# A change to a kernel

A Trainium2 kernel in Tile. Each change is traced through the code before it is run; then its result is given, and at the end why.

## The inputs

The reference program's inputs, by name, type and shape:

~~~text
L0_attn_x: float32 [2, 1024, 128]
L0_attn_ln_scale: float32 [128]
L0_attn_ln_bias: float32 [128]
L0_attn_wq: float32 [128, 128]
L0_attn_wk: float32 [128, 128]
L0_attn_wv: float32 [128, 128]
L0_ffn_gate_W: float32 [128, 8]
L0_ffn_W1: float32 [8, 128, 64]
L0_ffn_b1: float32 [8, 64]
L0_ffn_W2: float32 [8, 64, 128]
L0_ffn_b2: float32 [8, 128]
L0_ffn_Ws1: float32 [128, 64]
L0_ffn_bs1: float32 [64]
L0_ffn_Ws2: float32 [64, 128]
L0_ffn_bs2: float32 [128]
L0_ffn_route_scale: float32 []
L1_attn_Wq: float32 [128, 1024]
L1_attn_Wk: float32 [128, 512]
L1_attn_Wv: float32 [128, 512]
L1_attn_Wo: float32 [1024, 128]
L1_ffn_scale: float32 [128]
L1_ffn_gate_w: float32 [16, 128]
L1_ffn_gate_b: float32 [16]
L1_ffn_mlp1_w: float32 [16, 256, 128]
L1_ffn_mlp1_b: float32 [16, 256]
L1_ffn_mlp2_w: float32 [16, 128, 128]
L1_ffn_mlp2_b: float32 [16, 128]
~~~

## The kernel

This version passes the check below. Parts that the changes do not touch are left out, as marked.

~~~python
import math
from collections import Counter, defaultdict
from itertools import islice
from contextlib import ExitStack
import concourse.bass as bass
import concourse.tile as tile
from concourse import mybir
from concourse.masks import make_identity
F32 = mybir.dt.float32
F32R = mybir.dt.float32r
I32 = mybir.dt.int32
AF = mybir.ActivationFunctionType
ALU = mybir.AluOpType
AX = mybir.AxisListType
PE = mybir.EngineType.PE
PSUM = bass.MemoryType.PSUM
DRAM = bass.MemoryType.DRAM
D = 128
B = 2
T = 1024
NCHUNK = 4
CH = 512
TPC = 4
ORDER = """
# ... lines 25 to 28 left out
APART = (3, 4, 6, 7, 12, 14, 15, 18, 21, 22, 24, 26, 27, 28, 29, 30, 31)
INV_SQRT_D = 1.0 / float(D) ** 0.5
def cols(t, w=128):
    return slice(t * w, (t + 1) * w)
def run(*gens):
    for g in gens:
        for _ in g:
            pass
class Side:
    def __init__(self, net=None):
        self.q = []
        self.net = net
    def add(self, gen):
        self.q.append(gen)
    def step(self, n=1):
        while n > 0 and self.q:
            with ExitStack() as ctx:
                if self.net is not None:
                    for ins in self.net.marks.values():
                        ctx.enter_context(self.net.tc.issue_after(ins.ins))
                if next(self.q[0], self) is self:
                    self.q.pop(0)
                else:
                    n -= 1
    def drain(self):
        while self.q:
            self.step()
class Net:
    def __init__(self, tc, aps):
        self.tc = tc
        self.nc = tc.nc
        self.a = aps
    def pool(self, ctx, name, bufs=1, space=None, side=None):
        kw = {} if space is None else {"space": space}
        if space is not DRAM:
            kw["reuse_waits"] = "tile"
        if side is not None:
            kw["side"] = side
        return ctx.enter_context(self.tc.tile_pool(name=name, bufs=bufs, **kw))
    def setup(self, ctx):
# ... lines 69 to 71 left out
        self.nx = Counter()
        self.psu = None
        self.early = True
        self.const = self.pool(ctx, "const")
        self.small = self.pool(ctx, "small", 4)
# ... lines 77 to 81 left out
        self.x = [self.const.tile([128, TPC, D], F32, name=f"x_{c}") for c in range(NCHUNK)]
# ... lines 83 to 86 left out
        self.ident = self.const.tile([128, 128], F32, name="ident")
        make_identity(nc, self.ident)
        ones = self.tok.tile([128, CH], F32, tag="xT", name="ones")
        nc.vector.memset(ones, 1.0)
        self.ones_r = self.const.tile([128, 128], F32R, name="ones_r")
        nc.vector.tensor_copy(self.ones_r, ones[:, 0:128])
        self.ones = ones
    def pt(self, shape, name):
        return self.pst.tile(shape, F32, tag="t", name=name)
    def rsqrt(self, v, n, name):
        nc = self.nc
        y = self.small.tile([128, n], F32, tag="rsy", name=f"rs_{name}")
        w = self.small.tile([128, n], F32, tag="rsw", name=f"rw_{name}")
        nc.vector.tensor_single_scalar(w.bitcast(I32), v.bitcast(I32), 1, ALU.logical_shift_right)
        nc.vector.tensor_scalar(y.bitcast(I32), w.bitcast(I32), -1.0, float(0x5F3759DF), ALU.mult, ALU.add)
        for _ in range(3):
            nc.vector.tensor_mul(w, y, y)
            nc.vector.scalar_tensor_tensor(w, w, -0.5, v, ALU.mult, ALU.mult)
            nc.vector.scalar_tensor_tensor(y, w, 1.5, y, ALU.add, ALU.mult)
        return y
    def stats(self, srcs, name):
        nc = self.nc
        n = len(srcs)
        st = self.small.tile([128, n, nc.vector.BN_STATS_DIM], F32, tag="bnst", name=f"bs_{name}")
        mv = self.small.tile([128, n, 2], F32, tag="bnmv", name=f"mv_{name}")
        for i, src in enumerate(srcs):
            nc.vector.bn_stats(st[:, i, :], src)
            nc.vector.bn_aggr(mv[:, i, :], st[:, i, :])
            if i % 2 == 1:
                yield
        return mv
    def layer_norm(self, dsts, srcs, name, mul=1.0, eps=1e-5):
# ... lines 119 to 121 left out
        v = self.small.tile([128, n], F32, tag="rsv", name=f"rv_{name}")
# ... lines 123 to 125 left out
        for i in range(n):
# ... lines 127 to 129 left out
            if i % 2 == 1:
                yield
    def split(self, dst, src, lo=None):
        nc = self.nc
        nc.scalar.copy(dst[0], src)
        (lo or nc.vector).tensor_sub(dst[1], src, dst[0].bitcast(F32))
    def mm3(self, out, lhs, rhs, start=True, stop=True):
        for i, (l, r) in enumerate(((0, 0), (0, 1), (1, 0))):
            self.nc.tensor.matmul(out, lhsT=lhs[l], rhs=rhs[r], start=start and i == 0, stop=stop and i == 2)
    def transposes(self, dst, src):
        for t in range(TPC):
            self.nc.tensor.transpose(dst[:, cols(t)], src[:, t, :], self.ident)
    def attn0(self, ctx, cb, side_plan):
        nc, a = self.nc, self.a
        NG = 4
        wp = self.pool(ctx, "a0w")
        self.hot_r = wp.tile([128, CH], F32R, name="hot_r")
        nc.vector.tensor_copy(self.hot_r, self.ones)
        big = [self.pool(cb, "a0b0", side="right"), self.pool(ctx, "a0b1")]
        wk = self.pool(ctx, "a0wk", 2)
        ptp = self.pool(ctx, "a0pt", 8)
        ps_s = self.ps_s = self.pool(ctx, "a0s", 2, PSUM)
        def weight(name):
            return [wp.tile([128, 128], F32, name=name)] + [
                wp.tile([128, 128], F32R, name=f"{name}{i}") for i in range(2)
            ]
        wq, wk_, wq0, wk0 = (weight(x) for x in ("wq", "wk", "wq0s", "wk0s"))
        wv = wp.tile([128, 128], F32, name="wv")
        lnT = wp.tile([128, 2], F32, name="lnT")
        hm = wp.tile([128, 5], F32, name="hmask")
        mexp = [wp.tile([128, TPC, 128], F32R, name=f"mexp{i}") for i in range(2)]
        id_r = [wp.tile([128, 128], F32R, name=f"id_r{i}") for i in range(2)]
        lnsb = wp.tile([128, 2, D], F32, name="lnsb")
# ... lines 163 to 173 left out
        KS = [big[b].tile([128, NG, T], F32R, name=f"KS_{b}") for b in range(B)]
        V = [[big[b].tile([128, 4, 16, 32], F32, name=f"V_{b}_{i}") for i in range(2)] for b in range(B)]
        scratch = {}
        for k, c in [(0, 0), (1, 0), (1, 1), (0, 1), (1, 2), (1, 3), (0, 2), (0, 3)]:
            scratch[c, k] = self.dram.tile([NG, 4, 32, CH], F32, tag="a0d", name=f"{'qk'[k]}d_{c}", bufs=8)
        for c, k in list(scratch)[:3]:
            nc.sync.dma_start(out=scratch[c, k][:, :, 24:32, :], in_=self.hot_r.bitcast(F32))
        for x in mexp:
            nc.gpsimd.tensor_scalar_mul(x, self.ones.rearrange("p (t r) -> p t r", t=TPC), 0.0)
        nc.gpsimd.tensor_copy(id_r[0], self.ident)
        nc.gpsimd.tensor_scalar_mul(id_r[1], self.ident, hm[:, 4:5])
        self.load_x(2)
        self.load_x(3)
# ... lines 187 to 194 left out
        def prep_ln(cs, act=()):
# ... lines 196 to 198 left out
            v = self.small.tile([128, n], F32, tag="rsv", name=f"rv_a0_{cs[0]}")
            nc.vector.tensor_scalar(v, mv[:, :, 1], 1.000001, 1e-11, ALU.mult, ALU.add)
            rs = self.rsqrt(v, n, f"a0_{cs[0]}")
            if act:
                nm = self.small.tile([128, n], F32, tag="rsn", name=f"rn_a0_{cs[0]}")
                nc.vector.scalar_tensor_tensor(nm, mv[:, :, 0], -1.0, rs, ALU.mult, ALU.mult)
            yield
            for i, c in enumerate(cs):
                xn = xns[c] = self.tok.tile([128, TPC, D], F32, tag="xn", name=f"xn0_{c}")
                for t in range(TPC):
                    k = i * TPC + t
                    if c in act:
                        nc.scalar.activation(
                            xn[:, t, :], src[k], AF.Identity, bias=nm[:, k : k + 1], scale=rs[:, k : k + 1]
                        )
                    else:
                        nc.vector.tensor_scalar(
                            xn[:, t, :], src[k], mv[:, k, 0:1], rs[:, k : k + 1], ALU.subtract, ALU.mult
# ... lines 217 to 219 left out
        def prep_x0(c):
            tp = self.pt([128, CH], f"tp0_{c}")
            self.transposes(tp, xns[c])
            xT = self.tok.tile([128, CH], F32, tag="xT", name=f"xT0_{c}")
            xh = [self.hl.tile([128, CH], F32R, tag=f"fh{k}", name=f"xT{k}_{c}", bufs=3) for k in range(2)]
            nc.scalar.activation(xh[0], tp, AF.Identity, bias=lnT[:, 1:2], scale=lnT[:, 0:1])
            nc.vector.tensor_scalar(xT, tp, lnT[:, 0:1], lnT[:, 1:2], ALU.mult, ALU.add)
            nc.vector.tensor_sub(xh[1], xT, xh[0].bitcast(F32))
            xTs[c] = (xT, xh)
            yield
        def prep_x(c, dve=False):
            tp = self.pt([128, CH], f"tp0_{c}")
            self.transposes(tp, xns[c])
            xT = self.tok.tile([128, CH], F32, tag="xT", name=f"xT0_{c}")
            if dve:
                nc.vector.tensor_scalar(xT, tp, lnT[:, 0:1], lnT[:, 1:2], ALU.mult, ALU.add)
            else:
                nc.scalar.activation(xT, tp, AF.Identity, bias=lnT[:, 1:2], scale=lnT[:, 0:1])
            yield
            xh = [self.hl.tile([128, CH], F32R, tag=f"fh{k}", name=f"xT{k}_{c}", bufs=3) for k in range(2)]
# ... lines 240 to 242 left out
        def prep_q(c):
            p = self.pt([128, CH], f"pq_{c}")
            self.mm3(p, wq[1:], xTs[c][1])
            hl = [wk.tile([128, CH], F32R, tag=f"hl{k}", name=f"q{k}_{c}") for k in range(2)]
            self.split(hl, p)
            store(hl, (0, 0, 1), c, 0)
            if c < 2:
                qload(c)
            yield
        def qload(c):
            if c > 0:
                QM[c] = wk.tile([128, NG, CH], F32R, tag="QM", name=f"QM_{c}")
            bands(QM[c], scratch[c, 0], 0 if c else 1)
        def banded(dst, w, c, k):
            p = self.pt([128, CH], f"pb{k}_{c}")
            self.mm3(p, w[1:], xTs[c][1])
            t = wk.tile([128, CH], F32R, tag="bt", name=f"bt{k}_{c}")
            nc.scalar.activation(t, p, AF.Identity, bias=hm[:, 2 * k + 1 : 2 * k + 2], scale=hm[:, 2 * k : 2 * k + 1])
            nc.vector.tensor_sub(dst, p, t.bitcast(F32))
        def store(hl, order, c, k):
            d = scratch[c, k]
            for i, w in enumerate(order):
                nc.sync.dma_start(out=d[:, :, 8 * i : 8 * i + 8, :], in_=hl[w].bitcast(F32))
            return d
        def bands(dst, d, g0):
            nc.sync.dma_start(out=dst[:, g0:].bitcast(F32), in_=d[g0:].rearrange("g j r t -> (j r) g t"))
        def prep_k(c):
            p = self.pt([128, CH], f"pk_{c}")
            self.mm3(p, wk_[1:], xTs[c][1])
            hl = [wk.tile([128, CH], F32R, tag=f"hl{k}", name=f"k{k}_{c}") for k in range(2)]
            self.split(hl, p)
            bands(KS[c // 2][:, :, cols(c % 2, CH)], store(hl, (0, 1, 0), c, 1), 1 if c < 2 else 0)
            yield
        def prep_v(c):
            xT = xTs[c][0]
            p = self.pt([128, CH], f"pv_{c}")
            for t in range(TPC):
                nc.tensor.matmul(p[:, cols(t)], lhsT=xT[:, cols(t)], rhs=wv, start=True, stop=True)
            (nc.scalar.copy if c < 2 else nc.vector.tensor_copy)(
                V[c // 2][c % 2][:, :, :, 0:8], p.rearrange("p (t h d) -> p t h d", t=4, h=16)
            )
            yield
        def prep_res(c):
            xn = xns[c]
            nc.gpsimd.tensor_mul(xn, xn, lnsb[:, 0:1, :].to_broadcast([128, TPC, D]))
            nc.gpsimd.tensor_add(xn, xn, lnsb[:, 1:2, :].to_broadcast([128, TPC, D]))
            nc.gpsimd.tensor_add(self.x[c], self.x[c], xn)
            yield
        def prep(cs):
            yield from prep_ln(cs)
            for c in cs:
                yield from prep_x(c)
            for c in cs:
                yield from prep_k(c)
            for c in cs:
                yield from prep_q(c)
            for c in cs:
                yield from prep_v(c)
                yield from prep_res(c)
        QM = {}
        mxs = {}
        sts = []
        QX = {}
        def s_unit(n, t, h, pr):
            c, g = groups[n]
            if n not in mxs:
                mxs[n] = self.small.tile([128, 2, 4, TPC], F32, tag="mx", name=f"mx_{n}", bufs=3)
            ps = ps_s.tile([128, 2, CH], F32, tag="s", name=f"s_{n}_{t}_{h}_{pr}")
            for k in range(2):
                r = slice(32 * (2 * pr + k), 32 * (2 * pr + k) + 24)
                with ExitStack() as ctx:
                    if len(sts) > 5:
                        ctx.enter_context(self.tc.issue_after(sts[-5].ins))
                    self.last_s = nc.tensor.matmul(
                        ps[:, k, :], lhsT=QM[c][r, g, cols(t)], rhs=KS[c // 2][r, g, cols(h, CH)], start=True, stop=True
                    )
                if k == 0:
                    yield
            self.marks["V"] = nc.vector.tensor_reduce(
                mxs[n][:, h, 2 * pr : 2 * pr + 2, t : t + 1], ps, AX.X, ALU.max, negate=True
            )
        def dense(ps, k):
            for _ in range(k):
                nc.tensor.matmul(ps, lhsT=self.ones_r, rhs=self.hot_r, start=True, stop=True)
        def s_finish(n):
            m = mxs.pop(n)
            x = mexp[n % 2]
            nc.vector.tensor_tensor(
                x.rearrange("p t (j r) -> p j t r", j=4)[:, :, :, 24], m[:, 0], m[:, 1], ALU.min
            )
            def row():
                c, g = groups[n]
                ps = self.pt([128, CH], f"qx_{n}")
                nc.tensor.matmul(ps, lhsT=id_r[1], rhs=QM[c][:, g, :], start=True, stop=False)
                for t in range(TPC):
                    nc.tensor.matmul(ps[:, cols(t)], lhsT=x[:, t, :], rhs=id_r[0], start=False, stop=t == 3)
                QX[n] = wk.tile([128, CH], F32R, tag="QX", name=f"QX_{n}", bufs=3)
                nc.scalar.copy(QX[n], ps)
            due[now[0] + 4].append(row)
        pairs = [None, None]
        sts.clear()
        def st_unit(n, kt, j, wide=False):
            c, g = groups[n]
            if j % 2 == 0:
                pairs[0] = ptp.tile([128, 2, CH], F32, tag="pt", name=f"pt_{n}_{kt}_{j}")
                pairs[1] = ps_s.tile([128, 2, CH], F32, tag="s", name=f"stw_{n}_{kt}_{j}") if wide else None
            e = pairs[0][:, j % 2, :]
            w = pairs[1]
            ps = self.pt([128, CH], f"st_{n}_{kt}_{j}") if w is None else w[:, j % 2, :]
            sts.append(
                nc.tensor.matmul(
                    ps, lhsT=KS[c // 2][32 * j : 32 * j + 25, g, cols(kt)], rhs=QX[n][32 * j : 32 * j + 25, :],
                    start=True, stop=True,
                )
            )
            if w is None:
                self.marks["A"] = nc.scalar.activation(e, ps, AF.Exp, scale=INV_SQRT_D)
            elif j % 2 == 1:
                self.marks["A"] = nc.scalar.activation(pairs[0], w, AF.Exp, scale=INV_SQRT_D)
            return e
        avs = {}
        def av_half(n, kt, i, es):
            c, g = groups[n]
            if (kt, i) == (0, 0):
                avs[n] = self.psy.tile([128, CH], F32, tag="y", name=f"av_{n}")
            q = cols(i, 256)
            def av(j):
                return nc.tensor.matmul(
                    avs[n][cols(j, 32), q], lhsT=V[c // 2][kt // 4][:, kt % 4, 4 * g + j, :], rhs=es[j][:, q],
                    start=kt == 0 and i == 0, stop=kt == 7 and i == 1, tile_position=(0, 32 * j),
                )
            if (kt, i) == (0, 0):
                dense(avs[n], BURST)
            first = av(3)
            with self.tc.issue_after(first.ins):
                for j in (2, 1, 0):
                    av(j)
        def av_finish(n):
            o = wk.tile([128, CH], F32, tag="avs", name=f"avs_{n}", bufs=1)
            nc.scalar.copy(o, avs.pop(n))
            due[now[0] + 5].append(lambda: av_add(n, o))
        def av_add(n, o):
            c, g = groups[n]
            tp = self.pt([128, CH], f"avt_{n}")
            for t in range(TPC):
                nc.tensor.transpose(tp[:, cols(t)], o[:, cols(t)], self.ident)
            tv = tp.rearrange("p (t h e) -> p t h e", t=4, h=4)
            rz = self.small.tile([128, TPC, 4], F32, tag="rz", name=f"rz_{n}")
            nc.vector.reciprocal(rz, tv[:, :, :, 8])
            ov = self.small.tile([128, TPC, 4, 8], F32, tag="ov", name=f"ov_{n}", bufs=2)
# ... lines 393 to 395 left out
                )
            self.nx[("a0", c)] += 1
            xs = self.x[c][:, :, cols(g, 32)]
            nc.gpsimd.tensor_add(xs, xs, ov.rearrange("p t h e -> p t (h e)"))
        groups = [(c, g) for c in range(NCHUNK) for g in range(NG)]
        s_stream = [(n, t, h, pr) for n in range(16) for t in range(TPC) for h in range(2) for pr in range(2)]
        t_stream = [(n, kt, j) for n in range(16) for kt in range(8) for j in range(4)]
        LEAD = 19
        W0 = 22
        BURST = 5
        NW = 6
        AVLAG = 4
        hot = self.psy.tile([128, CH], F32, tag="y", name="hot")
        for _ in range(W0):
            nc.tensor.matmul(hot, lhsT=self.ones_r, rhs=self.hot_r, start=True, stop=True)
        run(prep_ln((0, 1), act=(1,)))
        run(prep_x(0), prep_x(1, True))
        QM[0] = wk.tile([128, NG, CH], F32R, tag="QM", name="QM_0")
        banded(QM[0][:, 0, :], wq0, 0, 0)
        for c in range(2):
            banded(KS[0][:, 0, cols(c, CH)], wk0, c, 1)
        side = Side(self)
        for g in (prep_k(0), prep_k(1), prep_q(0), prep_v(0), prep_v(1)):
            side.add(g)
        def warm(k):
            with self.tc.issue_after(self.last_s.ins):
                dense(hot, k)
        def s_gen():
            for n, t, h, pr in s_stream:
                yield from s_unit(n, t, h, pr)
                if (t, h, pr) == (3, 1, 1):
                    s_finish(n)
                yield
        sg = s_gen()
        now = [0]
        due = defaultdict(list)
        def tick():
            for f in due.pop(now[0], ()):
                f()
            now[0] += 1
        at = defaultdict(list)
        for n in range(16):
            for i in range(16):
                at[32 * n + 3 + AVLAG + (2 * i + 2 if i < 8 else 2 * i)].append((n, i // 2, i % 2))
        with self.tc.manual_schedule(engines={PE}):
            for u in range(2 * LEAD):
                next(sg)
                if u % 4 == 3 or u == 1:
                    warm(3 if side.q else NW)
                    side.step()
                tick()
            side.drain()
            for g in (prep_q(1), prep_res(0), prep_res(1)):
                side.add(g)
            es = {}
            over = False
            plan = {16: lambda: prep((2, 3))}
            plan.update(side_plan)
            u = 0
            while at or due:
                if over and u % 4 == 0:
                    dense(self.pt([128, CH], f"hot_{u}"), 1)
                if u in (136, 264):
                    qload(u // 128 + 1)
                if u in plan:
                    side.add(plan[u]())
                if u % (4 if u < 160 else 10 if u < 300 else 6) == 2:
                    if side.q:
                        side.step()
                        if not over and (u >= 160 or 16 < u < 54):
                            dense(self.pt([128, CH], f"hot_{u}"), 2)
                if u == 160:
                    assert not side.q
                if u < 9 and u % 2 == 0:
                    warm(2)
                if u < len(t_stream):
                    es[t_stream[u]] = st_unit(*t_stream[u], over)
                over = next(sg, True) is True
                if over and u % 4 == 1:
                    at[u + 2] = at.pop(u, []) + at.pop(u + 2, [])
                for n, kt, i in at.pop(u, ()):
                    av_half(n, kt, i, [es[n, kt, j] for j in range(4)])
                    if (kt, i) == (7, 1):
                        due[now[0] + 1].append(lambda n=n: av_finish(n))
                        if n == 7:
                            cb.close()
                tick()
                u += 1
            side.drain()
    def topk(self, sc, k, E, name):
# ... lines 486 to 488 left out
        s1 = self.small.tile([128, n, 1], F32, tag="tk1", name=f"tk1_{name}")
        eq = self.small.tile([128, n, E], F32, tag="tk2", name=f"tk2_{name}")
        work = self.small.tile([128, n, E], F32, tag="tk3", name=f"tk3_{name}")
        sel = self.small.tile([128, n, E], F32, tag="tk4", name=f"tk4_{name}")
        first = self.small.tile([128, n, 1], F32, tag="tk5", name=f"tk5_{name}")
        for i in range(k):
            cur = sc if i == 0 else work
            m = first if i == 0 else s1
            nc.vector.tensor_reduce(m, cur, AX.X, ALU.max)
            nc.vector.tensor_tensor(eq, cur, m.to_broadcast([128, n, E]), ALU.is_equal)
# ... lines 499 to 503 left out
            if i == 0:
                nc.vector.tensor_copy(sel, eq)
            else:
                nc.vector.tensor_add(sel, sel, eq)
            yield
        return sel, first
    def normalise(self, w, E, name):
        nc = self.nc
        n = w.shape[1]
        s = self.small.tile([128, n, 1], F32, tag="nrm", name=f"nrm_{name}")
        nc.vector.tensor_reduce(s, w[:, :, 0:E], AX.X, ALU.add)
        nc.vector.reciprocal(s, s)
        nc.vector.tensor_mul(w[:, :, 0:E], w[:, :, 0:E], s.to_broadcast([128, n, E]))
    def ffn0_weights(self):
# ... lines 518 to 520 left out
        self.f0gw = wp.tile([128, 8], F32, name="f0gw")
        self.f0w1 = [wp.tile([128, 576], F32, name="f0w1")] + [wp.tile([128, 576], F32R, name=f"f0w1{i}") for i in range(2)]
        self.f0b1 = wp.tile([128, 5], F32, name="f0b1")
        self.f0w2 = wp.tile([128, 5, 128], F32, name="f0w2")
        self.f0b2 = wp.tile([9, 128], F32, name="f0b2")
        self.f0rs = wp.tile([128, 1], F32, name="f0rs")
        self.idx = self.const.tile([128, 16], F32, name="idx")
# ... lines 528 to 536 left out
    def ffn0_front(self, c):
        nc = self.nc
        E = 8
        assert self.nx[("a0", c)] == 4
        xl = self.tok.tile([128, TPC, D], F32, tag="xn", name=f"f0xl_{c}")
# ... lines 542 to 544 left out
        def pt(shape, name):
            if self.psu is not None:
                return self.psu.tile(shape, F32, tag="v", name=name, bufs=1)
            return self.pt(shape, name)
        tp = pt([128, CH], f"f0tp_{c}")
        self.transposes(tp, xl)
        xT = self.tok.tile([128, CH], F32, tag="xT", name=f"f0T_{c}")
        nc.scalar.copy(xT, tp)
        yield
        xh = [self.hl.tile([128, CH], F32R, tag=f"fh{k}", name=f"f0x{k}_{c}", bufs=3) for k in range(2)]
# ... lines 555 to 557 left out
        for t in range(TPC):
            nc.tensor.matmul(lg[:, t, :], lhsT=xT[:, cols(t)], rhs=self.f0gw, start=True, stop=True)
        sc = self.small.tile([128, TPC, E], F32, tag="f0sc", name=f"f0sc_{c}")
        nc.scalar.activation(sc, lg, AF.Exp, scale=-1.0)
        nc.vector.tensor_scalar(sc, sc, 1.0, None, ALU.add)
        nc.vector.reciprocal(sc, sc)
        nc.vector.tensor_scalar(sc, sc, self.f0rs, None, ALU.mult)
        yield
        sel, _ = yield from self.topk(sc, 2, E, f"f0_{c}")
        g = self.small.tile([128, TPC, E + 1], F32, tag="f0g", name=f"f0g_{c}")
# ... lines 568 to 573 left out
        gT = self.hl.tile([E + 1, CH], F32, tag="fgT", name=f"f0gT_{c}", bufs=3)
        nc.scalar.copy(gT, gp)
        gd = self.dram.tile([E, CH], F32, tag="f0gd", name=f"f0gd_{c}", bufs=4)
        nc.sync.dma_start(out=gd, in_=gT[0:E])
        self.f0st[c] = (xh, gT, gd)
        yield
    def ffn0_up(self, c):
        nc, wk = self.nc, self.f0k
        xh, gT, gd = self.f0st[c]
        gb = [wk.tile([128, CH], F32, tag="f0gb", name=f"f0gb_{c}_{f}", bufs=4) for f in range(4)]
        for e in range(8):
            nc.sync.dma_start(
                out=gb[e // 2][cols(e % 2, 64), :], in_=gd[e : e + 1, :].to_broadcast([64, CH])
            )
        hs = []
        for f in (4, 0, 1, 2, 3):
            m = 128 if f < 4 else 64
            if self.psu is None:
                p = self.pt([128, CH], f"f0p_{c}_{f}")
            else:
                p = self.psu.tile([128, CH], F32, tag="u", name=f"f0p_{c}_{f}", bufs=3)
            self.mm3(p[:m], [w[:, 128 * f : 128 * f + m] for w in self.f0w1[1:]], xh)
            h = wk.tile([128, CH], F32, tag="f0h", name=f"f0h_{c}_{f}", bufs=8)
            nc.scalar.activation(h[:m], p[:m], AF.Gelu, bias=self.f0b1[:m, f : f + 1])
            if f < 4:
                (nc.gpsimd if f in (0, 2) else nc.vector).tensor_mul(h, h, gb[f])
            hs.append((h, m, f))
            if self.early:
                yield
        self.f0st[c] = (gT, hs)
        yield
    def ffn0_down(self, c):
        nc = self.nc
        gT, hs = self.f0st.pop(c)
        whole = self.early
        if whole:
            y = self.psy.tile([128, TPC, D], F32, tag="y", name=f"f0y_{c}")
        for t in range(TPC):
            yt = y[:, t, :] if whole else self.pt([128, D], f"f0y_{c}_{t}")
            nc.tensor.matmul(yt, lhsT=gT[:, cols(t)], rhs=self.f0b2, start=True, stop=False)
            for h, m, f in hs:
                nc.tensor.matmul(yt, lhsT=h[:m, cols(t)], rhs=self.f0w2[:m, f, :], start=False, stop=(f == 3))
            if not whole:
                xt = self.x[c][:, t, :]
# ... lines 618 to 624 left out
    def attn1_weights(self, ctx):
# ... lines 626 to 628 left out
        self.cos = wp.tile([128, T], F32, name="cos")
        self.sin = wp.tile([128, T], F32, name="sin")
        self.cmask = wp.tile([128, 128], F32, name="cmask")
        self.bmask = wp.tile([4, 4, 1], F32, name="bmask")
        self.a1wq = [wp.tile([128, 1024], F32R, name=f"a1wq{i}") for i in range(2)]
        self.a1wk = [wp.tile([128, 512], F32R, name=f"a1wk{i}") for i in range(2)]
        self.a1wvo = [wp.tile([128, 4, 256], F32R, name=f"a1wvo{i}") for i in range(2)]
        for ws, nm, i in ((self.a1wk, "a1wk", 0), (self.a1wq, "a1wq", 0), (self.a1wq, "a1wq", 1)):
            raw = self.tok.tile([128, CH], F32, tag="xT", name=f"r_{nm}{i}")
            ld(out=raw, in_=a[nm][:, cols(i, CH)])
            yield
            self.split([w[:, cols(i, CH)] for w in ws], raw, nc.gpsimd)
            yield
        for kv in range(4):
            raw = self.tok.tile([128, CH], F32, tag="xT", name=f"r_wvo{kv}")
# ... lines 644 to 646 left out
            p = self.pt([128, 256], f"wvo_{kv}")
            nc.tensor.matmul(p, lhsT=raw[:, 0:128], rhs=raw[:, 128:384], start=True, stop=True)
            self.split([w[:, kv, :] for w in self.a1wvo], p)
            yield
# ... lines 651 to 655 left out
    def attn1_pools(self, ctx):
        self.a1x = self.pool(ctx, "a1x", 1, side="right")
        self.a1p = self.pool(ctx, "a1p", 2, side="right")
        self.a1r = self.pool(ctx, "a1r", 2, side="right")
        self.a1k = self.pool(ctx, "a1wkp", 2, side="right")
    def attn1_x(self, b):
        return [self.a1x.tile([128, 2, CH], F32R, tag=f"a1xT{k}", name=f"a1xT{k}_{b}") for k in range(2)]
    def attn1_front(self, b, xh, i):
# ... lines 664 to 666 left out
        xl = self.tok.tile([128, TPC, D], F32, tag="xn", name=f"a1xl_{c}")
# ... lines 668 to 675 left out
    def rope(self, dst, p, i, name):
        nc, wk = self.nc, self.a1r
        cs = cols(i, CH)
        A = wk.tile([128, CH], F32, tag="rA", name=f"rA_{name}", bufs=2)
        Bt = wk.tile([128, CH], F32, tag="rB", name=f"rB_{name}")
        nc.vector.tensor_mul(A, p, self.cos[:, cs])
        nc.vector.tensor_mul(Bt[0:64], p[64:128], self.sin[64:128, cs])
        nc.vector.tensor_mul(Bt[64:128], p[0:64], self.sin[0:64, cs])
        nc.gpsimd.tensor_add(A, A, Bt)
        nc.scalar.copy(dst[0], A)
        nc.gpsimd.tensor_sub(dst[1], A, dst[0].bitcast(F32))
    def attn1_proj(self, b, kv, xh):
        nc, pp = self.nc, self.a1p
        K = [pp.tile([128, T], F32R, tag=f"K{k}", name=f"K{k}_{b}_{kv}") for k in range(2)]
        Q = [pp.tile([128, 2, T], F32R, tag=f"Q{k}", name=f"Q{k}_{b}_{kv}") for k in range(2)]
        V = pp.tile([128, 8, 2, 129], F32, tag="V", name=f"V_{b}_{kv}")
        def gen():
            nc.gpsimd.memset(V[:, :, :, 128:129], 1.0)
            for i in range(2):
                assert (b, i) in self.fronts
                xi = [w[:, i, :] for w in xh]
                p = self.pt([128, CH], f"kp_{b}_{kv}_{i}")
                self.mm3(p, [w[:, cols(kv)] for w in self.a1wk], xi)
                self.rope([w[:, cols(i, CH)] for w in K], p, i, f"k_{b}_{kv}_{i}")
                yield
                for h in range(2):
                    hh = 2 * kv + h
                    p = self.pt([128, CH], f"qp_{b}_{hh}_{i}")
                    self.mm3(p, [w[:, cols(hh)] for w in self.a1wq], xi)
                    self.rope([w[:, h, cols(i, CH)] for w in Q], p, i, f"q_{b}_{hh}_{i}")
                    yield
                for j in range(2):
                    p = self.pt([128, 2, 256], f"vp_{b}_{kv}_{i}_{j}")
                    for u in range(2):
                        self.mm3(
                            p[:, u, :], [w[:, i, cols(2 * j + u)] for w in xh], [w[:, kv, :] for w in self.a1wvo]
                        )
                    k0 = 4 * i + 2 * j
                    nc.scalar.copy(V[:, k0 : k0 + 2, :, 0:128], p.rearrange("p u (h d) -> p u h d", h=2))
                    yield
        return (K, Q, V), gen()
    def rows_apart(self, b, kv, qc):
        return 16 * b + 4 * kv + qc in APART
    def attn1_s(self, kvt, b, kv, qc, res):
        nc, wk = self.nc, self.a1k
        K, Q, V = kvt
        m = self.small.tile([128, 4], F32, tag="a1m", name=f"m_{b}_{kv}_{qc}")
        for t in range(2):
            qt = 2 * qc + t
            n = (qt + 1) * 128
            for h in range(2):
                col = m[:, 2 * h + t : 2 * h + t + 1]
                ini = -3.0e38
                for k0 in range(0, n, CH):
                    k1 = min(n, k0 + CH)
                    s = self.a1s.tile([128, CH], F32, tag="s", name=f"s_{b}_{kv}_{h}_{qt}_{k0}")
                    with ExitStack() as ctx:
                        if len(self.sts1) > 4:
                            ctx.enter_context(self.tc.issue_after(self.sts1[-4].ins))
                        nc.tensor.matmul(
                            s[:, 0 : k1 - k0], lhsT=Q[0][:, h, cols(qt)], rhs=K[0][:, k0:k1], start=True, stop=True
                        )
                    w = min(n - 128, k1) - k0
                    if w > 0:
                        pm = self.small.tile([128, 1], F32, tag="pm", name=f"pm_{b}_{kv}_{h}_{qt}_{k0}")
# ... lines 741 to 749 left out
        tp = self.pt([4, 128], f"mt_{b}_{kv}_{qc}")
        nc.tensor.transpose(tp, m, self.ident)
        if self.rows_apart(b, kv, qc):
            mb = wk.tile([128, 4, 128], F32, tag="mr", name=f"mb_{b}_{kv}_{qc}", bufs=3)
            nc.scalar.copy(mb[0:4, 0, :], tp)
            md = self.dram.tile([4, 128], F32, tag="a1md", name=f"md_{b}_{kv}_{qc}", bufs=4)
            nc.sync.dma_start(out=md, in_=mb[0:4, 0, :])
# ... lines 757 to 760 left out
        r = wk.tile([4, 4, 128], F32R, tag="mr", name=f"mr_{b}_{kv}_{qc}", bufs=3)
# ... lines 762 to 764 left out
    def attn1_st(self, kvt, b, kv, qc, kt, mr):
        nc, wk = self.nc, self.a1k
        K, Q, V = kvt
        last = kt == 2 * qc + 1
        w = 128 if last else 256
        q0 = 2 * qc * 128 + 256 - w
        p = self.pt([128, 2, 256], f"st_{b}_{kv}_{qc}_{kt}")
        o = p[:, :, 256 - w :]
        apart = self.rows_apart(b, kv, qc)
        for i, (l, r) in enumerate(((0, 0), (0, 1), (1, 0))):
            k = nc.tensor.matmul(
                o, lhsT=K[l][:, cols(kt)], rhs=Q[r][:, :, q0 : q0 + w], start=i == 0, stop=apart and i == 2
            )
        self.sts1.append(k)
        self.marks["E"] = k
        mv = mr.rearrange("p (h t) q -> p h (t q)", h=2)[:, :, 256 - w :]
        if not apart:
            nc.tensor.matmul(o, lhsT=self.ones_r[0:4, :], rhs=mv, start=False, stop=True)
        e = wk.tile([128, 2, 256], F32, tag="pt", name=f"pt_{b}_{kv}_{qc}_{kt}", bufs=4)
        if apart:
# ... lines 785 to 787 left out
        self.marks["A"] = k
        if kt >= 2 * qc:
            d = e[:, :, cols(kt - 2 * qc)]
            nc.gpsimd.affine_select(d, d, [[0, 2], [1, 128]], ALU.is_ge, 0.0, base=0, channel_multiplier=-1)
        return e
    def attn1_av(self, kvt, b, kv, qc, kt, e, acc):
        nc = self.nc
        V = kvt[2]
        for t in range(2):
            qt = 2 * qc + t
            if kt > qt:
                continue
            if kt == 0:
                if t == 0:
                    o = self.a1o.tile([128, CH], F32, tag="o", name=f"o_{b}_{kv}_{qt}")
                else:
                    o = self.psy.tile([128, CH], F32, tag="y", name=f"o_{b}_{kv}_{qt}")
                acc[t] = o[:, 0:258].rearrange("p (h d) -> p h d", h=2)
            for h in range(2):
                nc.tensor.matmul(
                    acc[t][:, h, :], lhsT=e[:, h, cols(t)], rhs=V[:, kt, h, :],
                    start=(kt == 0 and h == 0), stop=(kt == qt and h == 1),
                )
            if kt == qt:
                self.nx[("a1", 2 * b + qt // 4)] += 1
                rz = self.small.tile([128, 2, 1], F32, tag="a1rz", name=f"rz_{b}_{kv}_{qt}")
                nc.vector.reciprocal(rz, acc[t][:, :, 128:129])
                xt = self.x[2 * b + qt // 4][:, qt % 4, :]
                w = self.a1k.tile([128, 2, 128], F32, tag="fin", name=f"w_{b}_{kv}_{qt}", bufs=1)
# ... lines 817 to 820 left out
    def attn1(self, first, first_gen, xh, side_plan):
# ... lines 822 to 829 left out
        def proj_stream():
            for bk in order:
                if bk == (0, 0):
                    g = first_gen
                    pdone[bk] = 5
                else:
                    if bk[1] == 0:
                        extra.drain()
# ... lines 838 to 842 left out
        def s_stream():
            for b, kv, qc in units:
                need = 5 if qc < 2 else 10
                while pdone.get((b, kv), 0) < need:
                    next(ps)
                yield from self.attn1_s(kvts[(b, kv)], b, kv, qc, mres)
        ps = proj_stream()
        next(ps)
        ss = s_stream()
        lead = 0
        lag = []
        step = 0
        for u, (b, kv, qc) in enumerate(units):
# ... lines 856 to 858 left out
            while (b, kv, qc) not in mres:
                next(ss)
                lead += 1
            mr = mres.pop((b, kv, qc))
            acc = {}
            for kt in range(2 * qc + 2):
                e = self.attn1_st(kvt, b, kv, qc, kt, mr)
                step += 1
                while lead < 13 + step * 28 // 20:
                    next(ss, None)
                    lead += 1
                k, r = divmod(max(step - 3, 0), 20)
                want = min(5, 2 * step) + 10 * k + (min(10, r * 10 // 12 + 1) if step >= 3 else 0)
                while sum(pdone.values()) - 5 < want:
                    if next(ps, 1) == 1:
                        break
                extra.step()
                lag.append((kvt, b, kv, qc, kt, e, acc))
                if len(lag) > 1:
                    self.attn1_av(*lag.pop(0))
        for args in lag:
            self.attn1_av(*args)
        extra.drain()
    def ffn1_weights(self):
        nc, a = self.nc, self.a
        wp = self.f1wp
        E = 16
        ld = nc.sync.dma_start
        self.f1w1 = [wp.tile([128, E, 128], F32R, name=f"f1w1{i}") for i in range(2)]
        self.f1w2 = [wp.tile([128, E, 128], F32R, name=f"f1w2{i}") for i in range(2)]
        self.f1gw = wp.tile([128, E], F32, name="f1gw")
        self.f1gb = wp.tile([128, E], F32, name="f1gb")
        self.f1b1 = wp.tile([128, E], F32, name="f1b1")
        self.f1b2 = wp.tile([E, 128], F32, name="f1b2")
        self.f1sc = wp.tile([128, 1], F32, name="f1sc")
# ... lines 894 to 898 left out
        for nm, ws in (("f1w1", self.f1w1), ("f1w2", self.f1w2)):
            for q in range(4):
                raw = self.tok.tile([128, CH], F32, tag="xT", name=f"{nm}r{q}").rearrange("p (e i) -> p e i", e=4)
                ld(out=raw, in_=a[nm][:, 4 * q : 4 * q + 4, :])
                h, l = [w[:, 4 * q : 4 * q + 4, :] for w in ws]
                if ws is self.f1w1:
                    self.split((h, l), raw, nc.gpsimd)
                else:
                    nc.scalar.mul(h, raw, 8.0)
                    nc.vector.scalar_tensor_tensor(l, raw, 8.0, h.bitcast(F32), ALU.mult, ALU.subtract)
# ... lines 909 to 911 left out
    def ffn1_front(self, c):
        nc = self.nc
        E = 16
# ... lines 915 to 917 left out
        v = self.small.tile([128, 2 * TPC], F32, tag="f1v", name=f"f1v_{c}")
        nc.vector.tensor_scalar(v[:, 0:TPC], mv[:, :, 1], 1e-5, None, ALU.add)
        nc.vector.scalar_tensor_tensor(v[:, TPC:], v[:, 0:TPC], 1e-5, mv[:, :, 1], ALU.mult, ALU.add)
        rs = self.rsqrt(v, 2 * TPC, f"f1_{c}")
        yield
        xl = self.tok.tile([128, TPC, D], F32, tag="xl", name=f"f1xl_{c}")
        tt = self.tok.tile([128, TPC, D], F32, tag="xn", name=f"f1tt_{c}")
# ... lines 925 to 933 left out
        xT = self.tok.tile([128, CH], F32, tag="xT", name=f"f1T_{c}")
        nc.scalar.mul(xT, tp, self.f1sc)
        yield
        xh = [self.hl.tile([128, CH], F32R, tag=f"fh{k}", name=f"f1x{k}_{c}", bufs=3) for k in range(2)]
# ... lines 938 to 940 left out
        for t in range(TPC):
            nc.tensor.matmul(lg[:, t, :], lhsT=xT[:, cols(t)], rhs=self.f1gw, start=True, stop=True)
        g = self.small.tile([128, TPC, E], F32, tag="f1g", name=f"f1g_{c}")
        nc.vector.tensor_add(g, lg, self.f1gb.unsqueeze(1).to_broadcast([128, TPC, E]))
# ... lines 945 to 953 left out
        gT = self.hl.tile([E, CH], F32, tag="fgT", name=f"f1gT_{c}", bufs=3)
        nc.scalar.copy(gT, gp)
        gd = self.dram.tile([E, CH], F32, tag="f1gd", name=f"f1gd_{c}", bufs=4)
        nc.sync.dma_start(out=gd, in_=gT)
        self.f1st[c] = (xh, gT, gd)
        yield
    def ffn1_back(self, c, wk, pu, out):
        nc = self.nc
        E = 16
        LAG, PO = 7, (1, 3)
        F7 = 7.0 / (1.0 + math.exp(-1.702 * 7.0))
        xh, gT, gd = self.f1st.pop(c)
        gbs = []
        def bcast(e):
            gb = wk.tile([128, CH], F32, tag="f1gb", name=f"f1gb_{c}_{e}", bufs=8)
            nc.sync.dma_start(out=gb, in_=gd[e : e + 1, :].to_broadcast([128, CH]))
            gbs.append(gb)
        for e in range(4):
            bcast(e)
        y = self.psy.tile([128, CH], F32, tag="y", name=f"f1y_{c}")
        nc.tensor.matmul(y, lhsT=self.f1b2, rhs=gT, start=True, stop=False)
        hs = []
        for e in range(E + LAG):
            if e + 4 < E:
                bcast(e + 4)
            if e < E:
                p = pu.tile([128, CH], F32, tag="u", name=f"f1p_{c}_{e}")
                self.mm3(p, [w[:, e, :] for w in self.f1w1], xh)
                f = wk.tile([128, CH], F32, tag="f", name=f"f1f_{c}_{e}", bufs=5)
                nc.scalar.activation(f, p, AF.Gelu_apprx_sigmoid, bias=self.f1b1[:, e : e + 1])
                nc.vector.scalar_tensor_tensor(f, f, F7, gbs[e], ALU.min, ALU.mult)
                hs.append(f)
            d = e - 1
            if 0 <= d < E:
                fs = [wk.tile([128, CH], F32R, tag=f"fs{k}", name=f"f1s{k}_{c}_{d}", bufs=8) for k in range(2)]
                self.split(fs, hs[d], nc.gpsimd if d % 5 in PO else nc.vector)
                hs[d] = fs
            d = e - LAG
            if d >= 0:
                self.mm3(y, [w[:, d, :] for w in self.f1w2], hs[d], start=False, stop=d == E - 1)
            yield
        yT = wk.tile([128, CH], F32, tag="f1yT", name=f"f1yT_{c}")
        nc.scalar.copy(yT, y)
        yield
        tp = self.pt([128, TPC, D], f"f1ytp_{c}")
        for t in range(TPC):
            nc.tensor.transpose(tp[:, t, :], yT[:, cols(t)], self.ident)
        res = self.tok.tile([128, TPC, D], F32, tag="xl", name=f"res_{c}")
        nc.vector.tensor_add(res, self.x[c], tp)
        nc.sync.dma_start(out=out[c], in_=res)
        yield
def interleave(main, *sides, ratio=1):
    s = Side()
    for g in sides:
        s.add(g)
    for _ in main:
        s.step(ratio)
    s.drain()
def held(net, gen):
    while True:
        with ExitStack() as ctx:
            for ins in net.marks.values():
                ctx.enter_context(net.tc.issue_after(ins.ins))
            if next(gen, gen) is gen:
                return
        yield
def later(gen, n):
    for _ in range(n):
        yield
    yield from gen
# ... lines 1024 to 1026 left out
    def dump():
        for c in range(NCHUNK):
            tc.nc.sync.dma_start(out=out[c], in_=n.x[c])
# ... lines 1030 to 1071 left out
                def front1():
                    xh[1] = n.attn1_x(1)
                    yield from n.attn1_front(1, xh[1], 0)
                    yield from n.attn1_front(1, xh[1], 1)
                def weights1():
                    cr.close()
                    n.f1wp = n.pool(c2, "f1w")
                    yield from n.ffn1_weights()
# ... lines 1080 to 1141 left out
def kernel(**inputs):
# ... lines 1143 to 1148 left out
    for k, v in arrays.items():
        aps[k] = nc.dram_tensor(f"in_{k}", v.shape, mybir.dt.from_np(v.dtype), kind="ExternalInput").ap()
    aps["out"] = nc.dram_tensor("out_0", (B * T, D), F32, kind="ExternalOutput").ap()
# ... lines 1152 to 1156 left out
~~~

## The check

Each version is built for the chip and then run in the instruction-level simulator with its race detector on. The run must end, and the outputs must be finite and agree with the reference within bounds. A version can fail by a data race, a semaphore race, a deadlock, NaN or inf, wrong values, a read of memory that it has not written, or a refusal by the build. The simulator fills memory that was never written with NaN and refuses most reads of bytes that still belong to an earlier tile. Tile gives a tile its slot at its first write; tiles of one tag take their slots in the order in which the code first writes them, while other ready work may be reordered; a deadlock over slots is found when the kernel is built. The race detector takes semaphore waits and drains, with what follows from them, as order. Queue order serves between TensorE's matmuls and transposes, except in the row-tile case below; on another engine it does not order a compute instruction's write after an earlier compute instruction's read, whatever the distance. It also counts as data races, when nothing orders them, two engines on one PSUM bank and 32-partition quadrant, reads included; two matmuls from different row tiles of one tiling mode into one bank and quadrant; and two Pool instructions in which different Q7 cores both read or both write the same 16 partitions, the cores being counted from each operand's start partition. A wait on an engine's compute instruction covers its earlier compute instructions. Most reads of SBUF or PSUM bytes last written under another tensor's name are refused, padding included.

## Change 1, to the kernel above

~~~diff
--- before.py
+++ after.py
@@ -324,54 +324,55 @@
         def dense(ps, k):
             for _ in range(k):
                 nc.tensor.matmul(ps, lhsT=self.ones_r, rhs=self.hot_r, start=True, stop=True)
-        def s_finish(n):
-            m = mxs.pop(n)
+        def s_finish(n, v):
+            m = mxs[n] if v == 0 else mxs.pop(n)
             x = mexp[n % 2]
+            ts = slice(2 * v, 2 * v + 2)
             nc.vector.tensor_tensor(
-                x.rearrange("p t (j r) -> p j t r", j=4)[:, :, :, 24], m[:, 0], m[:, 1], ALU.min
+                x.rearrange("p t (j r) -> p j t r", j=4)[:, :, ts, 24], m[:, 0, :, ts], m[:, 1, :, ts], ALU.min
             )
             def row():
                 c, g = groups[n]
-                ps = self.pt([128, CH], f"qx_{n}")
-                nc.tensor.matmul(ps, lhsT=id_r[1], rhs=QM[c][:, g, :], start=True, stop=False)
-                for t in range(TPC):
-                    nc.tensor.matmul(ps[:, cols(t)], lhsT=x[:, t, :], rhs=id_r[0], start=False, stop=t == 3)
-                QX[n] = wk.tile([128, CH], F32R, tag="QX", name=f"QX_{n}", bufs=3)
-                nc.scalar.copy(QX[n], ps)
+                ps = self.pt([128, 256], f"qx_{n}_{v}")
+                nc.tensor.matmul(ps, lhsT=id_r[1], rhs=QM[c][:, g, cols(v, 256)], start=True, stop=False)
+                for t in range(2):
+                    nc.tensor.matmul(ps[:, cols(t)], lhsT=x[:, 2 * v + t, :], rhs=id_r[0], start=False, stop=t == 1)
+                QX[n, v] = wk.tile([128, 256], F32R, tag="QX", name=f"QX_{n}_{v}", bufs=4)
+                nc.scalar.copy(QX[n, v], ps)
             due[now[0] + 4].append(row)
         pairs = [None, None]
         sts.clear()
-        def st_unit(n, kt, j, wide=False):
+        def st_unit(n, v, kt, pr, wide=False):
             c, g = groups[n]
-            if j % 2 == 0:
-                pairs[0] = ptp.tile([128, 2, CH], F32, tag="pt", name=f"pt_{n}_{kt}_{j}")
-                pairs[1] = ps_s.tile([128, 2, CH], F32, tag="s", name=f"stw_{n}_{kt}_{j}") if wide else None
-            e = pairs[0][:, j % 2, :]
+            if pr == 0:
+                pairs[0] = ptp.tile([128, 2, CH], F32, tag="pt", name=f"pt_{n}_{v}_{kt}")
+                pairs[1] = ps_s.tile([128, 2, CH], F32, tag="s", name=f"stw_{n}_{v}_{kt}") if wide else None
+            e = pairs[0][:, pr, :]
             w = pairs[1]
-            ps = self.pt([128, CH], f"st_{n}_{kt}_{j}") if w is None else w[:, j % 2, :]
-            sts.append(
-                nc.tensor.matmul(
-                    ps, lhsT=KS[c // 2][32 * j : 32 * j + 25, g, cols(kt)], rhs=QX[n][32 * j : 32 * j + 25, :],
-                    start=True, stop=True,
+            ps = self.pt([128, CH], f"st_{n}_{v}_{kt}_{pr}") if w is None else w[:, pr, :]
+            for k in range(2):
+                r = slice(64 * pr + 32 * k, 64 * pr + 32 * k + 25)
+                mm = nc.tensor.matmul(
+                    ps[:, cols(k, 256)], lhsT=KS[c // 2][r, g, cols(kt)], rhs=QX[n, v][r, :], start=True, stop=True
                 )
-            )
+            sts.append(mm)
             if w is None:
                 self.marks["A"] = nc.scalar.activation(e, ps, AF.Exp, scale=INV_SQRT_D)
-            elif j % 2 == 1:
+            elif pr == 1:
                 self.marks["A"] = nc.scalar.activation(pairs[0], w, AF.Exp, scale=INV_SQRT_D)
             return e
         avs = {}
-        def av_half(n, kt, i, es):
+        def av_half(n, v, kt, es):
             c, g = groups[n]
-            if (kt, i) == (0, 0):
+            begin = (v, kt) == (0, 0)
+            if begin:
                 avs[n] = self.psy.tile([128, CH], F32, tag="y", name=f"av_{n}")
-            q = cols(i, 256)
             def av(j):
                 return nc.tensor.matmul(
-                    avs[n][cols(j, 32), q], lhsT=V[c // 2][kt // 4][:, kt % 4, 4 * g + j, :], rhs=es[j][:, q],
-                    start=kt == 0 and i == 0, stop=kt == 7 and i == 1, tile_position=(0, 32 * j),
+                    avs[n][cols(j, 32), cols(v, 256)], lhsT=V[c // 2][kt // 4][:, kt % 4, 4 * g + j, :],
+                    rhs=es[j // 2][:, cols(j % 2, 256)], start=begin, stop=(v, kt) == (1, 7), tile_position=(0, 32 * j),
                 )
-            if (kt, i) == (0, 0):
+            if begin:
                 dense(avs[n], BURST)
             first = av(3)
             with self.tc.issue_after(first.ins):
@@ -399,12 +400,12 @@
             nc.gpsimd.tensor_add(xs, xs, ov.rearrange("p t h e -> p t (h e)"))
         groups = [(c, g) for c in range(NCHUNK) for g in range(NG)]
         s_stream = [(n, t, h, pr) for n in range(16) for t in range(TPC) for h in range(2) for pr in range(2)]
-        t_stream = [(n, kt, j) for n in range(16) for kt in range(8) for j in range(4)]
-        LEAD = 19
+        t_stream = [(n, v, kt, pr) for n in range(16) for v in range(2) for kt in range(8) for pr in range(2)]
+        LEAD = 11
         W0 = 22
         BURST = 5
         NW = 6
-        AVLAG = 4
+        AVLAG = 2
         hot = self.psy.tile([128, CH], F32, tag="y", name="hot")
         for _ in range(W0):
             nc.tensor.matmul(hot, lhsT=self.ones_r, rhs=self.hot_r, start=True, stop=True)
@@ -423,8 +424,8 @@
         def s_gen():
             for n, t, h, pr in s_stream:
                 yield from s_unit(n, t, h, pr)
-                if (t, h, pr) == (3, 1, 1):
-                    s_finish(n)
+                if t % 2 == 1 and (h, pr) == (1, 1):
+                    s_finish(n, t // 2)
                 yield
         sg = s_gen()
         now = [0]
@@ -436,7 +437,7 @@
         at = defaultdict(list)
         for n in range(16):
             for i in range(16):
-                at[32 * n + 3 + AVLAG + (2 * i + 2 if i < 8 else 2 * i)].append((n, i // 2, i % 2))
+                at[32 * n + 3 + AVLAG + (2 * i + 2 if i < 8 else 2 * i)].append((n, i // 8, i % 8))
         with self.tc.manual_schedule(engines={PE}):
             for u in range(2 * LEAD):
                 next(sg)
@@ -466,16 +467,16 @@
                             dense(self.pt([128, CH], f"hot_{u}"), 2)
                 if u == 160:
                     assert not side.q
-                if u < 9 and u % 2 == 0:
+                if u < 7 and u % 2 == 0:
                     warm(2)
                 if u < len(t_stream):
                     es[t_stream[u]] = st_unit(*t_stream[u], over)
                 over = next(sg, True) is True
                 if over and u % 4 == 1:
                     at[u + 2] = at.pop(u, []) + at.pop(u + 2, [])
-                for n, kt, i in at.pop(u, ()):
-                    av_half(n, kt, i, [es[n, kt, j] for j in range(4)])
-                    if (kt, i) == (7, 1):
+                for n, v, kt in at.pop(u, ()):
+                    av_half(n, v, kt, [es[n, v, kt, pr] for pr in range(2)])
+                    if (v, kt) == (1, 7):
                         due[now[0] + 1].append(lambda n=n: av_finish(n))
                         if n == 7:
                             cb.close()
~~~

### Trace

1. Hunks in order.
- `s_finish(n, v)`: the min is taken over two query tiles `ts`; `mxs[n]` is popped only at v == 1; writes column 24 of each 32-band of `mexp[n % 2]`. `row()` uses a [128, 256] PSUM tile of tag "t" and writes `QX[n, v]`, [128, 256] F32R, tag "QX", bufs 4 (was [128, 512], bufs 3).
- `st_unit(n, v, kt, pr)`: two matmuls per unit, rows `64*pr + 32*k` onward, outputs `ps[:, cols(k, 256)]` of one [128, 512] fp32 PSUM tile; one Exp per unit.
- `av_half(n, v, kt)`: writes `avs[n][cols(j, 32), cols(v, 256)]`, reads `es[j // 2][:, cols(j % 2, 256)]`; start at (0, 0), stop at (1, 7).
- `t_stream` becomes (n, v, kt, pr); LEAD 19 to 11; AVLAG 4 to 2.
- `s_gen` calls `s_finish` after t = 1 and t = 3.
- `at` holds (n, i // 8, i % 8).
- `warm(2)` for u < 7; the main loop unpacks the new tuples.

2. Is `QX[n, v]` built before `st_unit` names it? Each s unit costs two `next(sg)` calls: one yield after k == 0, one in `s_gen`. A group has 16 units, 32 calls. `s_finish(0, 0)` follows unit 7 (t=1, h=1, pr=1), reached in call 16, lead trip u = 15 with now = 15, so `row` is due at 19. The lead loop runs 22 trips, so the tick of trip 19 emits it, before main u = 0 reads `QX[0, 0]`. In the main loop now = 22 + u, and trip u makes call 23 + u. `s_finish(0, 1)` is call 32, u = 9, now = 31, due 35, emitted at u = 13; `t_stream[16]` is the first (0, 1) unit. For n = 1, v = 0: call 48, u = 25, row at u = 29, needed at u = 32. In general each row comes three trips early. Last: call 512, u = 489, row at 493, needed at 496. The dictionary keys exist in time.

3. Are the min and the row correct? At v == 0 the reduces for t = 0, 1, both h and both pr, have written `mxs[n][:, h, 2pr:2pr+2, t]`, exactly what `m[:, 0, :, ts]` and `m[:, 1, :, ts]` read. Shapes agree: [128, 4, 2] on all three operands. `row` reads `x[:, 2v + t, :]`, whose column 24 was just written and whose other columns were zeroed by `tensor_scalar_mul(x, ..., 0.0)`. The first matmul, `start=True`, covers all 256 columns; the two others add onto its halves. One group per tile, padded to a bank. The four "QX" slots hold two groups; `QX[n, 0]` is last read at u = 32n + 15, long before `QX[n+2, 0]` at u = 32n + 61. These places hold.

4. Do the AV steps find their inputs? `at` key for v = 0, kt: 32n + 5 + 2kt + 2; the exps are emitted at 32n + 2kt and +1. For v = 1, i = 8 + kt: key 32n + 21 + 2kt, exps at 32n + 16 + 2kt and +1. Keys collide at 32n + 21, i = 7 appended before i = 8, so order is kept. Head j = 2pr + k sits at `es[pr][:, cols(k, 256)]`, matching `es[j // 2][:, cols(j % 2, 256)]`. For accumulation: `dense(avs[n], BURST)` writes the whole bank; at (0, 0) each `av(j)` with start clears the bits of its own quadrant; v = 1, kt = 0 has no start, finds columns 256 to 511 clear and overwrites. The Trainium skill, "PSUM — Partial Sum Buffer", describes this idiom for groups on disjoint columns. The four `av(j)` all contract over 128 rows and differ only in column tile. The sums come out right.

5. Does the prep arrive in time with the shorter lead? Lead steps of `side` happen at u = 1, 3, 7, 11, 15, 19; each generator has one yield, so `prep_k(0)` is emitted at u = 1 and the rest follow, then `side.drain()`. Group 0 uses the banded `QM[0][:, 0]` and `KS[0][:, 0]`, emitted before the loop. Group 1 starts at call 33, main u = 10, after the drain. Group 4 starts at call 129, u = 106; `prep_q(1)` steps at u = 2. Group 8 starts at call 257, u = 234, after `qload(2)` at 136 and the assert at 160; group 12 at u = 362, after `qload(3)` at 264. Lines of `setup`, `prep_ln` and `side_plan` are left out. The printed order gives every read a writer first.

6. Do the two matmuls of `st_unit` collide? First trip, u = 0, (0, 0, 0, 0), `over` false, so `ps = self.pt([128, CH], ...)`: 512 fp32 = 2 KiB per partition, one bank.
- k = 0: `r = slice(0, 25)`, `lhsT=KS[0][0:25, 0, cols(0)]`, `rhs=QX[0, 0][0:25, :]`, output `ps[:, 0:256]`, bytes 0 to 1023.
- k = 1: `r = slice(32, 57)`, output `ps[:, 256:512]`, bytes 1024 to 2047 of the same bank.
Both have 128 output partitions, all four quadrants. The Trainium skill, "TensorE: Matmul & The Clock Gate", says the row tile position follows the operands' start partition, so these are row tiles 0 and 32 of one mode (25 rows in a 32-row tile), and such matmuls run concurrently. For pr = 1 the tiles are 64 and 96, same picture.

7. What orders k = 0 before k = 1? Nothing stands between them in `for k in range(2)`. Both write disjoint columns and share no read-after-write; they get only TensorE queue order. The check accepts queue order except across row tiles of one tiling mode, and counts two matmuls from different such row tiles into one bank and quadrant, when nothing orders them, as a data race. The Trainium skill, "PSUM — Partial Sum Buffer", states that different row tiles may not access one bank at once and that software must synchronise them. In the old code each row tile j wrote its own `self.pt` tile, and in the wide case `w[:, j % 2, :]`, separate banks; `s_unit` likewise gives k its own bank through `ps[:, k, :]`. The change packs two row tiles into one bank on every unit, wide ones included. The second `start=True` clearing bits is harmless here, since nothing accumulates.

8. Space and slots. QX shrinks from 6 KiB to 4 KiB per partition. `ptp` still takes one tile per two trips; the longest hold is 7 trips, about four of 8 slots. PSUM use is unchanged. Neither a refusal nor a slot deadlock appears in the printed lines.

9. Weighing. Indices, accumulation and timing are consistent. The one fault found is certain on every schedule: the first `st_unit`, at main u = 0, issues row tiles 0 and 32 into one bank with no wait. The forecast is a data race reported there, ahead of any value error.

Verdict before the run: it fails with a data race (chance of passing: 6 in 100).

### Result

The version failed with a data race.

~~~text
PsumBankConflict: PSUM bank conflict (core 0): PE WRITE(st_0_0_0_0_438) and the earlier PE WRITE(st_0_0_0_0_438) both use PSUM bank 1, partitions 0-31, and nothing orders them: the earlier instruction is PE instruction #102 and engine PE is only synchronized with PE instructions through #97. PSUM collision: two Tensor Engine matmuls from different row tiles (stationary operands at SBUF partitions 0 and 32, tiling mode 32x128) write the same PSUM bank quadrant (partitions 0-127 and 0-127) without ordering. The PE array runs different row tiles of one tiling mode concurrently; on trn2 this is NRT error 1004 (PSUM_COLLISION) at 4 or more fp32 columns per matmul and silently wrong sums at 1-2 columns.
Prior Instruction I-439 :  PE Matmult wait:S[Activation_49]>=21 out=[dt.float32@st_0_0_0_0_438_set:[[512, 128], [1, 256]]] in=[dt.float32r@QX_0_0_429_set:[[256, 25], [1, 256]], dt.float32r@KS_0_149_set:[[4096, 25], [1, 128]]] start_tensor_calc=True stop_tensor_calc=True tile_size=(32, 128) tile_position=(0, 0) 
Current Instruction I-440 :  PE Matmult out=[dt.float32@st_0_0_0_0_438_set+256:[[512, 128], [1, 256]]] in=[dt.float32r@QX_0_0_429_set+8192:[[256, 25], [1, 256]], dt.float32r@KS_0_149_set+131072:[[4096, 25], [1, 128]]] start_tensor_calc=True stop_tensor_calc=True tile_size=(32, 128) tile_position=(32, 0)  update:S[PE_49]+=4
~~~

## Trying a fix

Step 7 found it: I-439 and I-440 are k = 0 and k = 1 of the first `st_unit`, row tiles 0 and 32 in bank 1 through `ps[:, cols(k, 256)]`. Each bank needs one row tile; its two halves can take two key tiles of one head.

~~~diff
--- before.py
+++ after.py
@@ -343,21 +343,21 @@
         pairs = [None, None]
         sts.clear()
-        def st_unit(n, v, kt, pr, wide=False):
+        def st_unit(n, v, kp, j, wide=False):
             c, g = groups[n]
-            if pr == 0:
-                pairs[0] = ptp.tile([128, 2, CH], F32, tag="pt", name=f"pt_{n}_{v}_{kt}")
-                pairs[1] = ps_s.tile([128, 2, CH], F32, tag="s", name=f"stw_{n}_{v}_{kt}") if wide else None
-            e = pairs[0][:, pr, :]
+            if j % 2 == 0:
+                pairs[0] = ptp.tile([128, 2, CH], F32, tag="pt", name=f"pt_{n}_{v}_{kp}_{j}")
+                pairs[1] = ps_s.tile([128, 2, CH], F32, tag="s", name=f"stw_{n}_{v}_{kp}_{j}") if wide else None
+            e = pairs[0][:, j % 2, :]
             w = pairs[1]
-            ps = self.pt([128, CH], f"st_{n}_{v}_{kt}_{pr}") if w is None else w[:, pr, :]
+            ps = self.pt([128, CH], f"st_{n}_{v}_{kp}_{j}") if w is None else w[:, j % 2, :]
+            r = slice(32 * j, 32 * j + 25)
             for k in range(2):
-                r = slice(64 * pr + 32 * k, 64 * pr + 32 * k + 25)
                 mm = nc.tensor.matmul(
-                    ps[:, cols(k, 256)], lhsT=KS[c // 2][r, g, cols(kt)], rhs=QX[n, v][r, :], start=True, stop=True
+                    ps[:, cols(k, 256)], lhsT=KS[c // 2][r, g, cols(2 * kp + k)], rhs=QX[n, v][r, :], start=True, stop=True
                 )
             sts.append(mm)
             if w is None:
                 self.marks["A"] = nc.scalar.activation(e, ps, AF.Exp, scale=INV_SQRT_D)
-            elif pr == 1:
+            elif j % 2 == 1:
                 self.marks["A"] = nc.scalar.activation(pairs[0], w, AF.Exp, scale=INV_SQRT_D)
             return e
@@ -371,5 +371,5 @@
                 return nc.tensor.matmul(
                     avs[n][cols(j, 32), cols(v, 256)], lhsT=V[c // 2][kt // 4][:, kt % 4, 4 * g + j, :],
-                    rhs=es[j // 2][:, cols(j % 2, 256)], start=begin, stop=(v, kt) == (1, 7), tile_position=(0, 32 * j),
+                    rhs=es[j][:, cols(kt % 2, 256)], start=begin, stop=(v, kt) == (1, 7), tile_position=(0, 32 * j),
                 )
             if begin:
@@ -401,5 +401,5 @@
         groups = [(c, g) for c in range(NCHUNK) for g in range(NG)]
         s_stream = [(n, t, h, pr) for n in range(16) for t in range(TPC) for h in range(2) for pr in range(2)]
-        t_stream = [(n, v, kt, pr) for n in range(16) for v in range(2) for kt in range(8) for pr in range(2)]
+        t_stream = [(n, v, kp, j) for n in range(16) for v in range(2) for kp in range(4) for j in range(4)]
         LEAD = 11
         W0 = 22
@@ -476,5 +476,5 @@
                     at[u + 2] = at.pop(u, []) + at.pop(u + 2, [])
                 for n, v, kt in at.pop(u, ()):
-                    av_half(n, v, kt, [es[n, v, kt, pr] for pr in range(2)])
+                    av_half(n, v, kt, [es[n, v, kt // 2, j] for j in range(4)])
                     if (v, kt) == (1, 7):
                         due[now[0] + 1].append(lambda n=n: av_finish(n))
~~~

Both matmuls of a unit now use row tile `32 * j`, so queue order suffices; wide units keep separate banks. There are still 512 units, and `QX` is needed at the same trips. AV for kt = 0 comes at u = 7, after its four exps at 0 to 3; for v = 1 at 21, after 16 to 19. No tile grows, and the eight "pt" slots still cover the hold. The remaining risk is the shorter lead against left-out plans. Chance of passing: 85 in 100.

The patched version passed the check.

The pass confirms the cure: both matmuls of a bank now sit in row tile `32 * j`, and the values come out within bounds; it was not run on a chip. No order was added, and the query halves, `LEAD = 11` and `AVLAG = 2` all stay. Given up is slack: the first v = 1 AV step, at u = 21, now follows its last exp by two trips, not four. No other printed place needs mending.

## Why change 1 failed

The deciding rule is the one that step 7 cites from the PSUM page: different row tiles may not use one bank at once, disjoint columns or not. The passing kernel kept it by giving each head `j` its own `self.pt` tile, or its own bank `w[:, j % 2, :]`.

The fault would show on a chip too (not run): that page and the message agree on error 1004 at 4 or more fp32 columns, and these write 256.

The trace in hindsight. Steps 6 and 7 decided it, and both hold.

Step 3 holds on recount: call 32n + 80 falls at u = 32n + 57, so the row for `QX[n+2, 0]` comes at u = 32n + 61. Step 8 is false in "the longest hold is 7 trips, about four of 8 slots": once `over` is true, from u = 490, `at[u + 2] = at.pop(u, []) + at.pop(u + 2, [])` moves the steps of u = 493 to 495, so the tile taken at u = 486 is held 9 trips and five of the 8 slots are in use. Eight slots still suffice. Step 1's "one Exp per unit" and the exp trips of step 4 are false for the wide pairs, from u = 492, where one Exp at the second trip covers both units; each AV step still comes after it.

Step 5 rested partly on left-out lines (`setup`, `prep_ln`, `side_plan`) and said so. The failing run reported only the race, so it tested no values. The patched version rewrites `st_unit` and `t_stream` but first and last reads each `QX[n, v]` at the same trips, and it leaves the other lines of steps 2, 3 and 5 alone, so its pass bears out their conclusions, as it does the disjoint-column accumulation of step 4; the exp trips and the `es` layout of step 4 were replaced by the patch.

To carry over. When a change lets several matmuls write one PSUM bank, compare the start partitions of their operands: if they fall in different row tiles of one tiling mode and the outputs share a bank and quadrant, give the outputs separate banks, move the operands to one row tile as the patch does, or put a wait or an explicit drain between the matmuls, since TensorE queue order alone does not separate row tiles.
